# A change to a kernel

A Trainium2 kernel in raw Bass. Each change is traced through the code before it is run; then its result is given, and at the end why.

## The inputs

From the reference program:

~~~python
kernel_name = 'mk_prb_d1_jaxref_r4_88d2cc'
~~~

The reference program's inputs, by name, type and shape:

~~~text
L0_attn_x: float32 [16, 512, 256]
L0_attn_Wq: float32 [256, 256]
L0_attn_Wk: float32 [256, 256]
L0_attn_Wv: float32 [256, 256]
L0_attn_Wo: float32 [256, 256]
L0_attn_qn_w: float32 [16]
L0_attn_kn_w: float32 [16]
L0_ffn_centroids: float32 [8, 256]
L0_ffn_ln_g: float32 [256]
L0_ffn_ln_b: float32 [256]
L0_ffn_w1: float32 [8, 256, 1024]
L0_ffn_b1: float32 [8, 1024]
L0_ffn_w2: float32 [8, 1024, 256]
L0_ffn_b2: float32 [8, 256]
~~~

## The kernel

This version passes the check below. Parts that the changes do not touch are left out, as marked.

~~~python
import numpy as np
import concourse.bass as bass
from concourse import mybir
from contextlib import ExitStack
F32 = mybir.dt.float32
F32R = mybir.dt.float32r
BF16 = mybir.dt.bfloat16
I32 = mybir.dt.int32
U32 = mybir.dt.uint32
ALU = mybir.AluOpType
ACT = mybir.ActivationFunctionType
AX = mybir.AxisListType
B, N, D = 16, 512, 256
H, DH = 16, 16
E, F = 8, 1024
T = B * N
C = T // E
P = 128
NT = T // P
CH = N // P
# ... lines 21 to 23 left out
RMS_EPS = float(np.finfo(np.float32).eps)
LOWEST = float(np.finfo(np.float32).min)
# ... lines 26 to 38 stand in the diff
COLS = NT // PERIODS
# ... lines 40 to 47 left out
def scored(at):
    m = SCORE_FROM + at // 2
    return m if at >= 0 and at % 2 == 0 and m < B else None
# ... lines 51 to 56 stand in the diff
    parts_dram = nc.dram_tensor("parts", (2, 2, 2, P, N), F32, kind="Internal").ap()
    shift_dram = nc.dram_tensor("shifts", (2, 32, P), F32, kind="Internal").ap()
    with ExitStack() as ctx:
        def sb(name, shape, dt=F32):
            return ctx.enter_context(nc.sbuf_tensor(name, shape, dt))
        def ps(name, shape):
            return ctx.enter_context(nc.psum_tensor(name, shape, F32))
        def sem(name):
            return ctx.enter_context(nc.semaphore(name))
# ... lines 66 to 70 left out
        flag = sb("flag", [1, 1], I32)
        eps_rms = sb("eps_rms", [P, 1])
# ... lines 73 to 79 stand in the diff
        rstd = [sb(f"rstd{i}", [P, CH]) for i in range(2)]
# ... lines 81 to 92 left out
        full = sb("full", [P, 2, N])
# ... lines 94 to 100 stand in the diff
        otok = sb("otok", [P, 16, 32])
# ... lines 102 to 108 stand in the diff
        scores = sb("scores", [P, E, NT])
# ... lines 110 to 124 stand in the diff
        gem = sb("gem", [P, CAND])
        gt = sb("gt", [P, NT], BF16)
# ... lines 127 to 139 stand in the diff
        slot_i = sb("slot_i", [P, NT], I32)
        slot_div = sb("slot_div", [P, NT], I32)
# ... lines 142 to 149 stand in the diff
        R = ps("R", [P, N])
# ... lines 151 to 157 stand in the diff
            sem(f"s_{n}") for n in ("proj", "raw", "sq", "ssq", "lg", "rs", "rk", "rq", "full", "hi", "lo", "hi_out", "lo_out"))
# ... lines 159 to 178 stand in the diff
                e.wait_ge(s_stack[u], 192 * nb)
            for i in range(2):
                e.dma_start(parts_dram[u, i, 0], hi[:, i, :].bitcast(F32)).then_inc(s_hi_out, 16)
        def put_lo(e, nb, u):
            e.wait_ge(s_lo, 2 * (2 * nb + u + 1))
            for i in range(2):
                e.dma_start(parts_dram[u, i, 1], lo[:, i, :].bitcast(F32)).then_inc(s_lo_out, 16)
# ... lines 186 to 212 left out
        def sync_program(e):
            load_x(e, 0)
            for n in "qkv":
# ... lines 216 to 225 stand in the diff
            e.wait_ge(c_dve, 1)
            for u in range(2):
                put_hi(e, 0, u)
# ... lines 229 to 257 stand in the diff
                e.wait_ge(s_xT, 2 * m + 1)
# ... lines 259 to 265 stand in the diff
            for d in range(KD):
# ... lines 267 to 271 left out
        def project_qk(e, nb, i):
            u, n = i // 2, "qk"[i % 2]
# ... lines 274 to 279 stand in the diff
                d, (pw, px) = j // 3, PRODUCTS[j % 3]
                ins = e.matmul(W[i % 2][:, :], w[n][pw][:, d, u * P:(u + 1) * P], (xh, xl)[px][nb % 2][:, d, :],
                               start=(j == 0), stop=(j == 5))
# ... lines 283 to 292 stand in the diff
                    d, (px, pw) = j // 3, PRODUCTS[j % 3]
                    ins = e.matmul(W[i][:, c * D:(c + 1) * D], (xh, xl)[px][nb % 2][:, d, at:at + P], w["v"][pw][:, d, :],
                                   start=(j == 0), stop=(j == 5))
            ins.then_inc(s_vp, 1)
# ... lines 297 to 305 stand in the diff
# ... lines 306 to 323 left out
        def weigh(e, t):
            b, u, g, c = t // 16, t // 8 % 2, t // 4 % 2, t % 4
            e.wait_ge(s_exp, 2 * t + 2)
            if t % 16 == 0:
                e.wait_ge(s_v, 2 * b + 2)
            if c == 0 and t:
                e.wait_ge(s_oT, t // 4)
# ... lines 331 to 337 stand in the diff
# ... lines 338 to 346 left out
            e.transpose(S[0][0:32, 0, 0:P], mx[:, :, :, :].rearrange("p a b c -> p (a b c)"), k["ident"][:, :]).then_inc(g_turn, 1)
            e.wait_ge(g_shl, n + 1)
# ... lines 349 to 366 stand in the diff
        def order_tensor(e, i):
            e.wait_ge(r_col, i + 1)
# ... lines 369 to 371 left out
            ins.then_inc(r_order, 1)
        def tensor_program(e):
            e.wait_ge(c_const, 16 * CONSTS)
# ... lines 375 to 394 left out
            for b in range(B):
                nb = b + 1
                for kk in range(PERIODS):
# ... lines 398 to 410 left out
                    if scored(at - 3) is not None:
# ... lines 412 to 423 stand in the diff
                        turn_x(e, scored(at - 2), 1)
# ... lines 425 to 433 left out
        def evict_xT(e, m, d):
            e.wait_ge(s_turn, 2 * m + d + 1)
            if m >= XRING:
                e.wait_ge(s_xl, 2 * (m - XRING) + 2)
            e.activation(xT[m % XRING][:, d, :], R[:, :], ACT.Copy).then_inc(s_xT, 1)
        def inverse_rms(e, nb, u):
            n = 2 * nb + u
            e.wait_ge(s_ssq, n + 1)
            if n:
                e.wait_ge(s_rs, n)
            e.activation(lg[:, :], ssq[:, :], ACT.Ln, bias=eps_rms[:, 0:1], scale=1.0 / DH).then_inc(s_lg, 1)
            e.wait_ge(s_lg, n + 1)
            if nb:
                e.wait_ge(s_rk, 2 * (n - 1))
# ... lines 448 to 459 stand in the diff
                e.wait_ge(s_pv, (n - RING) // 2 + 1)
            e.activation(prob[n % RING][:, :, :], S[n % 2][:, :, :], ACT.Exp).then_inc(s_exp, 1)
        def scalar_program(e):
            e.preload_act_table_set("natural_log_exp_and_others")
            for i, n in enumerate("qkv"):
                e.wait_ge(c_w[n], 16)
                e.activation(w[n][0][:, :, :], land[n], ACT.Copy).then_inc(c_hi, 1)
            evict_xT(e, 0, 0)
# ... lines 468 to 477 stand in the diff
                for kk in range(PERIODS):
                    at = PERIODS * b + kk
                    if scored(at - 2) is not None:
# ... lines 481 to 491 stand in the diff
                    softmax(e, 4 * at + 2)
                    softmax(e, 4 * at + 3)
            for i in range(2):
# ... lines 495 to 505 stand in the diff
                e.wait_ge(s_ln, 6 * (m - 1))
            for c in range(CH):
                ins = e.bn_aggr(mv[m % 2][:, c, :], st[m % 2][:, c, :])
            ins.then_inc(s_mv, 1)
# ... lines 510 to 516 stand in the diff
# ... lines 517 to 519 left out
            e.transpose(sT[:, :, :].rearrange("p c e -> p (c e)"), R[:, 0:P]).then_inc(s_sT, 1)
            e.wait_ge(s_sT, m + 1)
            e.wait_ge(s_ln, 6 * m + 6)
            if m:
                e.wait_ge(s_score, m)
            e.tensor_tensor(sm[:, :, :], sT[:, :, 0:E], rstd2[m % 2][:, :].unsqueeze(2).broadcast_to([P, CH, E]),
                            ALU.mult).then_inc(s_sm, 1)
            e.wait_ge(s_sm, m + 1)
            e.tensor_tensor(scores[:, :, CH * m:CH * (m + 1)].rearrange("p e c -> p c e"), sm[:, :, :],
                            oc[:, :].unsqueeze(1).broadcast_to([P, CH, E]), ALU.add).then_inc(s_score, 1)
        def turn_raw(e, nb, i):
            u, n = i // 2, i % 2
            e.wait_ge(s_proj, 4 * nb + i + 1)
            if nb:
                e.wait_ge(s_full, 2 * nb + u - 1)
            e.transpose(raw[u][:, n, :], W[n][:, :]).then_inc(s_raw, 1)
        def sum_squares(e, nb, u):
            n = 2 * nb + u
            e.wait_ge(s_sq, 2 * n + 2)
            if n:
                e.wait_ge(s_lg, n)
            e.tensor_reduce(ssq[:, :], sq[:, :, :].rearrange("p n (r d) -> p (n r) d", d=DH), AX.X, ALU.add).then_inc(s_ssq, 1)
        def turn_back(e, nb, u):
            n = 2 * nb + u
            e.wait_ge(s_rq, n + 1)
            if n:
                e.wait_ge(s_lo, 2 * n)
            e.transpose(full[:, :, :].rearrange("p n t -> p (n t)"), raw[u][:, :, :].rearrange("p n t -> p (n t)")).then_inc(s_full, 1)
        def copy_v(e, nb, i):
            e.wait_ge(s_vp, 2 * nb + i + 1)
            if nb >= 2:
                e.wait_ge(s_pv, 16 * (nb - 1))
            e.tensor_copy(v[nb % 2][:, 2 * i:2 * i + 2, :, 0:DH],
                          W[i][:, :].rearrange("p (c h d) -> p c h d", c=2, h=H)).then_inc(s_v, 1)
# ... lines 554 to 567 left out
        def shift_vector(e, n):
# ... lines 569 to 573 left out
            e.tensor_scalar(mx[:, :, :, :], mx[:, :, :, :], -1.0, None, ALU.mult).then_inc(g_neg, 1)
# ... lines 575 to 577 left out
# ... lines 578 to 603 stand in the diff
            n = STEPS * ex + i
# ... lines 605 to 693 stand in the diff
                t = COLS * i + j
                e.tensor_scalar(hot_p[i % 2][:, j, :], iota[:, :], slot_p[:, t:t + 1], None, ALU.is_equal)
                ins = e.tensor_scalar(hot_t[i % 2][:, j, :], iota[:, 0:NT], slot_t[:, t:t + 1], tokens[:, t:t + 1],
                                      ALU.is_equal, ALU.mult)
            ins.then_inc(r_col, 1)
        def keep_order(e):
            e.wait_ge(r_order, PERIODS)
            e.tensor_copy(k["order_rows"][:, :], R[:, 0:NT])
        def vector_program(e):
            moments(e, 0)
# ... lines 704 to 709 stand in the diff
                            ALU.mult).then_inc(c_gain, 1)
            e.scalar_tensor_tensor(wq_row[:, :], qk_row[:, 0, :], SCALE, qk_row[:, 1, :], ALU.mult, ALU.mult).then_inc(c_wq, 1)
# ... lines 712 to 714 left out
            e.tensor_scalar(flag[:, :], flag_f[:, :], SAFE_BOUND / DH, None, ALU.is_gt).then_inc(c_flag, 1)
# ... lines 716 to 722 stand in the diff
            ins.then_inc(c_dve, 1)
            e.wait_ge(c_oc, 1)
            e.tensor_copy(oc[:, :], pv[:, 0:E]).then_inc(c_ocs, 1)
# ... lines 726 to 741 left out
            for b in range(B):
                nb = b + 1
                for kk in range(PERIODS):
                    at = PERIODS * b + kk
# ... lines 746 to 766 stand in the diff
                        place(e, ex - 1)
                    if ex is not None and ex < E - 1:
# ... lines 769 to 776 left out
                    if ex == E - 1 and i == 1:
# ... lines 778 to 783 stand in the diff
                        turn_o(e, b, 0)
                    if b and kk == 0:
# ... lines 786 to 793 stand in the diff
        def inverse_std(e, m):
# ... lines 795 to 798 left out
            e.tensor_tensor(veps[i][:, :], mv[i][:, :, 1], k["eps_ln"][:, :], ALU.add).then_inc(s_ln, 1)
# ... lines 800 to 802 left out
            e.tensor_tensor(rstd[i][:, :], veps[i][:, :], k["half"][:, 0:CH], ALU.pow).then_inc(s_ln, 1)
            e.wait_ge(s_ln, n + 2)
            e.tensor_tensor(var2[i][:, :], rstd[i][:, :], rstd[i][:, :], ALU.mult).then_inc(s_ln, 1)
            e.wait_ge(s_ln, n + 3)
            e.tensor_tensor(var2[i][:, :], var2[i][:, :], mv[i][:, :, 1], ALU.mult).then_inc(s_ln, 1)
# ... lines 808 to 811 left out
        def split_x(e, nb):
            src, i = xT[nb % XRING], nb % 2
            e.wait_ge(s_xT, 2 * nb + 2)
            if nb >= 2:
                e.wait_ge(s_vp, 2 * (nb - 1))
            e.tensor_copy(xh[i][:, :, :], src[:, :, :]).then_inc(s_xh, 1)
            e.wait_ge(s_xh, nb + 1)
            for d in range(KD):
                e.tensor_tensor(xl[i][:, d, :], src[:, d, :], xh[i][:, d, :].bitcast(F32), ALU.subtract).then_inc(s_xl, 1)
        def square(e, nb, i):
            u, n = i // 2, i % 2
            e.wait_ge(s_raw, 4 * nb + i + 1)
            if 2 * nb + u:
                e.wait_ge(s_ssq, 2 * nb + u)
            e.tensor_tensor(sq[:, n, :], raw[u][:, n, :], raw[u][:, n, :], ALU.mult).then_inc(s_sq, 1)
        def scale_qk(e, nb, u):
            n = 2 * nb + u
            q, kk = (raw[u][:, i, :].rearrange("p (r d) -> p r d", d=DH) for i in range(2))
            e.wait_ge(s_rs, n + 1)
            e.tensor_tensor(q, q, rs[u][:, 0:32].unsqueeze(2).broadcast_to([P, 32, DH]), ALU.mult).then_inc(s_rk, 1)
            e.tensor_tensor(kk, kk, rs[u][:, 32:64].unsqueeze(2).broadcast_to([P, 32, DH]), ALU.mult).then_inc(s_rk, 1)
            e.wait_ge(s_rk, 2 * n + 1)
            e.tensor_tensor(q, q, wq_row[:, :].unsqueeze(1).broadcast_to([P, 32, DH]), ALU.mult).then_inc(s_rq, 1)
        def split_qk(e, nb, u):
# ... lines 836 to 852 left out
        def split_o(e, b, u):
            n = 2 * b + u
            e.wait_ge(s_on, n + 1)
            if b:
                e.wait_ge(s_wo, 2 * b)
            e.tensor_copy(onh[:, u, :], onf[:, :]).then_inc(s_onh, 1)
            e.wait_ge(s_onh, n + 1)
            e.tensor_tensor(onl[:, u, :], onf[:, :], onh[:, u, :].bitcast(F32), ALU.subtract).then_inc(s_onl, 1)
        def gpsimd_program(e):
# ... lines 862 to 867 left out
            e.affine_select(out=below[:, :], in_=below[:, :], compare_op=ALU.is_ge, fill=0.0,
                            base=-1, pattern=[[1, P]], channel_multiplier=-1).then_inc(c_below, 1)
# ... lines 870 to 884 left out
            split_x(e, 1)
            for b in range(B):
# ... lines 887 to 910 stand in the diff
# ... lines 911 to 915 left out
def experts(nc, a, out, k):
# ... lines 917 to 920 left out
    with ExitStack() as ctx:
        def sb(name, shape, dt=F32):
            return ctx.enter_context(nc.sbuf_tensor(name, shape, dt))
        def sem(name):
            return ctx.enter_context(nc.semaphore(name))
# ... lines 926 to 931 left out
        order = k["order_rows"]
# ... lines 933 to 939 left out
        st = sb("e_st", [P, CH, 6])
        mv = [sb(f"e_mv{u}", [P, CH, 2]) for u in range(2)]
# ... lines 942 to 1107 left out
        def moments(e, n, c):
            if c == 0:
                e.wait_ge(f_g[n % 2], 16 * CH * (n // 2 + 1))
                if n:
                    e.wait_ge(f_mv, n)
            ins = e.bn_stats(st[:, c, :], g[n % 2][:, c, :])
            if c == CH - 1:
                ins.then_inc(f_bn, 1)
# ... lines 1116 to 1255 left out
def kernel(**inputs):
    import concourse.bacc as bacc
    from concourse.bass_utils import run_bass_kernel_spmd
# ... lines 1259 to 1268 stand in the diff
        "wv": on_partitions(i["L0_attn_Wv"].T),
        "wo": on_partitions(i["L0_attn_Wo"].T.reshape(KD, 2, 4, DH, D).transpose(0, 2, 1, 3, 4).reshape(D, D)),
# ... lines 1271 to 1276 left out
        "b2": i["L0_ffn_b2"],
# ... lines 1278 to 1285 stand in the diff
    for name, v in arrays.items():
# ... lines 1287 to 1293 left out
~~~

## The check

Each version is built for the chip and then run in the instruction-level simulator with its race detector on. The run must end, and the outputs must be finite and agree with the reference within bounds. A version can fail by a data race, a semaphore race, a deadlock, NaN or inf, wrong values, a read of memory that it has not written, or a refusal by the build. The simulator fills memory that was never written with NaN and refuses most reads of bytes that still belong to an earlier tile. The race detector takes semaphore waits and drains, with what follows from them, as order. Queue order serves between TensorE's matmuls and transposes, except in the row-tile case below; on another engine it does not order a compute instruction's write after an earlier compute instruction's read, whatever the distance. It also counts as data races, when nothing orders them, two engines on one PSUM bank and 32-partition quadrant, reads included; two matmuls from different row tiles of one tiling mode into one bank and quadrant; and two Pool instructions in which different Q7 cores both read or both write the same 16 partitions, the cores being counted from each operand's start partition. A wait on an engine's compute instruction covers its earlier compute instructions. Most reads of SBUF or PSUM bytes last written under another tensor's name are refused, padding included.

## Change 1, to the kernel above

~~~diff
--- before.py
+++ after.py
@@ -26,13 +26,22 @@
 SCALE = DH ** -0.5
 SAFE_BOUND = 60.0
 BITS = 3
-STEPS = -(-32 // BITS)
 CAND = 2 ** BITS - 1
+LOW_BITS = 14
+HIGH_STEPS = (32 - LOW_BITS) // BITS
+LOW_STEPS = -(-LOW_BITS // BITS)
+STEPS = HIGH_STEPS + LOW_STEPS
+UNIT = 2.0 ** (LOW_BITS + 1)
+START = -2.0 ** (31 - LOW_BITS) * UNIT
+TAKEN = -2.0 ** 21 * UNIT
+STEP = [UNIT * 2.0 ** (BITS * i) for i in reversed(range(HIGH_STEPS))] + [2.0 ** (BITS * i) for i in reversed(range(LOW_STEPS))]
 PRODUCTS = ((0, 0), (0, 1), (1, 0))
 HS = 32
 PERIODS = 8
 RING = 6
 XRING = 10
+XB = 3
+VW = DH + 1
 SCORE_FROM = 2
 ROUTE = 32
 ROUNDS = STEPS + 1
@@ -51,6 +60,16 @@
 def routed(at):
     ex, i = divmod(at - ROUTE, ROUNDS)
     return (ex, i) if 0 <= ex < E else (None, None)
+def qk_at(nb, i):
+    if nb == 1:
+        return i
+    return PERIODS * (nb - 2) + 6 + i if i < 2 else PERIODS * (nb - 1) + i - 2
+def v_at(nb, i):
+    return 4 + i if nb == 1 else PERIODS * (nb - 1) + 2 + i
+def squares_at(nb, u):
+    return qk_at(nb, 1) + 2 if u == 0 else PERIODS * (nb - 1) + 5
+def back_at(nb, u):
+    return squares_at(nb, u) + 2
 def attention_and_routing(nc, a, out, k):
     x_batch = a["x"].rearrange("b (c p) d -> b p c d", p=P)
     out_batch = out.rearrange("(b c p) d -> b p c d", c=CH, p=P)
@@ -73,7 +92,7 @@
         cent = sb("cent", [P, KD, E])
         centg = sb("centg", [P, KD, 32])
         oc = sb("oc", [P, E])
-        xb = [sb(f"xb{i}", [P, CH, D]) for i in range(2)]
+        xb = [sb(f"xb{i}", [P, CH, D]) for i in range(XB)]
         st = [sb(f"st{i}", [P, CH, 6]) for i in range(2)]
         mv = [sb(f"mv{i}", [P, CH, 2]) for i in range(2)]
         veps = [sb(f"veps{i}", [P, CH]) for i in range(2)]
@@ -94,7 +113,7 @@
         hi = sb("hi", [P, 2, N], F32R)
         lo = sb("lo", [P, 2, N], F32R)
         stack = {n: [sb(f"st{n}{u}", [P, 4, N], F32R) for u in range(2)] for n in "qk"}
-        v = [sb(f"v{i}", [P, CH, H, 32]) for i in range(2)]
+        v = [sb(f"v{i}", [P, CH, H, VW]) for i in range(2)]
         prob = [sb(f"prob{i}", [P, 2, N]) for i in range(RING)]
         oT = [sb(f"oT{i}", [P, 16, 32]) for i in range(2)]
         rden = [sb(f"rden{i}", [P, 16]) for i in range(2)]
@@ -102,7 +121,7 @@
         onf = sb("onf", [P, N])
         onh = sb("onh", [P, 2, N], F32R)
         onl = sb("onl", [P, 2, N], F32R)
-        ao = sb("ao", [P, 2, D])
+        ao = [sb(f"ao{i}", [P, 2, D]) for i in range(2)]
         mx = sb("mx", [P, 4, 2, CH])
         sh = [sb(f"sh{i}", [32, P], F32R) for i in range(2)]
         shf = sb("shf", [32, P])
@@ -110,15 +129,8 @@
         tokens = sb("tokens", [P, NT])
         ones_h = sb("ones_h", [P, P], BF16)
         below = sb("below", [P, P], BF16)
-        cand_bits = sb("cand_bits", [P, STEPS, CAND], I32)
-        steps_f = sb("steps_f", [P, STEPS])
-        zc = sb("zc", [P, CAND], I32)
-        sgn = sb("sgn", [P, CAND], I32)
-        thr = sb("thr", [P, CAND], I32)
-        zcur = sb("zcur", [P, 1], I32)
-        mask = sb("mask", [P, 1], I32)
-        best = sb("best", [P, 1], I32)
-        zadd = sb("zadd", [P, 1], U32)
+        cand = sb("cand", [P, STEPS, CAND])
+        best = sb("best", [P, 1])
         digit = sb("digit", [P, 1])
         ge = sb("ge", [P, CAND, NT], BF16)
         part_cnt = sb("part_cnt", [P, CAND], BF16)
@@ -127,13 +139,12 @@
         gt_cnt = sb("gt_cnt", [P, 1], BF16)
         eq = sb("eq", [P, NT], BF16)
         need = sb("need", [P, 1])
-        cols = sb("cols", [P, NT])
         zero = sb("zero", [P, NT])
-        csum = sb("csum", [P, NT])
+        csum = sb("csum", [P, 1 + NT])
         rank = sb("rank", [P, NT])
         tie = sb("tie", [P, NT])
         sel = sb("sel", [P, NT], BF16)
-        sel_i = sb("sel_i", [P, NT], I32)
+        taken = sb("taken", [P, NT])
         sel_last = sb("sel_last", [P, NT], BF16)
         rank_last = sb("rank_last", [P, NT])
         slot = sb("slot", [P, NT])
@@ -142,8 +153,6 @@
         slot_p = sb("slot_p", [P, NT])
         slot_t = sb("slot_t", [P, NT])
         iota = sb("iota", [P, P])
-        base = sb("base", [P, 1])
-        lowest = sb("lowest", [P, 1])
         S = [ps(f"S{i}", [P, 2, N]) for i in range(2)]
         pv = ps("pv", [P, N])
         W = [ps(f"W{i}", [P, N]) for i in range(2)]
@@ -151,7 +160,7 @@
         c_w = {n: sem(f"c_load_{n}") for n in "qkvo"}
         c_const, c_hi, c_lo, c_wq, c_flag, c_gain, c_offb, c_oc, c_ocs, c_dve, c_pool, c_below = (
             sem(f"c_{n}") for n in ("const", "hi", "lo", "wq", "flag", "gain", "offb", "oc", "ocs", "dve", "pool", "below"))
-        s_x = [sem(f"s_x{i}") for i in range(2)]
+        s_x = [sem(f"s_x{i}") for i in range(XB)]
         s_bn, s_mv, s_ln, s_xn, s_turn, s_xT, s_sc, s_sT, s_sm, s_score, s_xh, s_xl = (
             sem(f"s_{n}") for n in ("bn", "mv", "ln", "xn", "turn", "xT", "sc", "sT", "sm", "score", "xh", "xl"))
         s_proj, s_raw, s_sq, s_ssq, s_lg, s_rs, s_rk, s_rq, s_full, s_hi, s_lo, s_hi_out, s_lo_out = (
@@ -159,20 +168,25 @@
         s_stack = [sem(f"s_stack{u}") for u in range(2)]
         s_vp, s_v, s_qk, s_exp, s_pv, s_oT, s_rden, s_otok, s_on, s_onh, s_onl, s_wo, s_ao = (
             sem(f"s_{n}") for n in ("vp", "v", "qk", "exp", "pv", "oT", "rden", "otok", "on", "onh", "onl", "wo", "ao"))
-        s_out = sem("s_out")
+        s_out = [sem(f"s_out{i}") for i in range(2)]
         g_mm, g_red, g_neg, g_turn, g_shf, g_shh, g_shl, g_out, g_in = (
             sem(f"g_{n}") for n in ("mm", "red", "neg", "turn", "shf", "shh", "shl", "out", "in"))
-        r_init, r_thr, r_ge, r_pc, r_cnt, r_dg, r_za, r_z, r_ch, r_tie, r_rank, r_place, r_col, r_order = (
-            sem(f"r_{n}") for n in ("init", "thr", "ge", "pc", "cnt", "dg", "za", "z", "ch", "tie", "rank", "place", "col", "order"))
+        r_split, r_key, r_ge, r_pc, r_cnt, r_dg, r_best, r_ch, r_tie, r_sel, r_rank, r_place, r_last, r_col, r_order = (
+            sem(f"r_{n}") for n in ("split", "key", "ge", "pc", "cnt", "dg", "best", "ch", "tie", "sel", "rank", "place", "last",
+                                    "col", "order"))
         land = {n: xT[6 + i][:, 0, :].rearrange("p (d f) -> p d f", d=KD) for i, n in enumerate("qkvo")}
         offb = sq[:, 0, 0:KD * P].rearrange("p (d f) -> p d f", d=KD)
         hot_p = [raw[i][:, :, :].rearrange("p n t -> p (n t)").rearrange("p (t q) -> p t q", t=COLS) for i in range(2)]
         hot_t = [sq[:, i, :].rearrange("p (t q) -> p t q", t=COLS) for i in range(2)]
-        CONSTS = 9
+        word = xb[0][:, 0:2, :].rearrange("p c d -> p (c d)").bitcast(I32)
+        part = xb[1][:, 0:2, :].rearrange("p c d -> p (c d)").bitcast(I32)
+        low = xb[2][:, 0:2, :].rearrange("p c d -> p (c d)").rearrange("p (e t) -> p e t", e=E)
+        high_key, low_key = R[:, 5 * NT:6 * NT], R[:, 6 * NT:7 * NT]
+        CONSTS = 8
         def load_x(e, m):
-            if m >= 2:
-                e.wait_ge(s_turn, 2 * (m - 2) + 2)
-            e.dma_start(xb[m % 2][:, :, :], x_batch[m]).then_inc(s_x[m % 2], 16)
+            if m >= XB:
+                e.wait_ge(s_turn, 2 * (m - XB) + 2)
+            e.dma_start(xb[m % XB][:, :, :], x_batch[m]).then_inc(s_x[m % XB], 16)
         def put_hi(e, nb, u):
             e.wait_ge(s_hi, 2 * nb + u + 1)
             if nb:
@@ -216,10 +230,11 @@
                 e.dma_start(land[n], a[f"w{n}"]).then_inc(c_w[n], 16)
             for dst, src in ((k["ident"][:, :], a["ident"]), (qk_row[:, :, :], a["qk_row"]), (cent[:, :, :], a["centroids"]),
                              (k["gain"][:, :], a["ln_g"]), (k["offset"][:, :], a["ln_b"]), (tokens[:, :], a["tokens"]),
-                             (cand_bits[:, :, :], a["cand_bits"]), (steps_f[:, :], a["steps_f"]), (iota[:, :], a["iota"])):
+                             (cand[:, :, :], a["cand"]), (iota[:, :], a["iota"])):
                 e.dma_start(dst, src).then_inc(c_const, 16)
             load_x(e, 1)
             e.dma_start(land["o"], a["wo"]).then_inc(c_w["o"], 16)
+            load_x(e, 2)
             e.wait_ge(c_flag, 2)
             needed = e.value_load(flag[0:1, 0:1], min_val=0, max_val=1)
             e.wait_ge(c_pool, 1)
@@ -229,29 +244,22 @@
                 put_lo(e, 0, u)
                 if u == 0:
                     get_stack(e, 0, 0)
-            load_x(e, 2)
             for b in range(B):
                 nb = b + 1
                 with e.If(needed > 0):
                     shift_sync(e, 2 * b, 0)
+                if b:
+                    put_hi(e, b, 1)
+                    put_lo(e, b, 1)
                 get_stack(e, b, 1)
-                for m in (4 * b + 3, 4 * b + 4):
-                    if m < B:
-                        load_x(e, m)
                 with e.If(needed > 0):
                     shift_sync(e, 2 * b + 1, 1)
-                if 4 * b + 5 < B:
-                    load_x(e, 4 * b + 5)
                 if nb < B:
                     put_hi(e, nb, 0)
                     put_lo(e, nb, 0)
                     get_stack(e, nb, 0)
-                if 4 * b + 6 < B:
-                    load_x(e, 4 * b + 6)
-                if nb < B:
-                    put_hi(e, nb, 1)
-                    put_lo(e, nb, 1)
-            e.wait_ge(s_out, 32 * B)
+            for i in range(2):
+                e.wait_ge(s_out[i], 16 * B)
         def turn_x(e, m, d):
             e.wait_ge(s_xn, m + 1)
             if d:
@@ -259,7 +267,7 @@
             elif m:
                 e.wait_ge(s_sT, m)
             for c in range(CH):
-                ins = e.transpose(R[:, c * P:(c + 1) * P], xb[m % 2][:, c, d * P:(d + 1) * P], k["ident"][:, :])
+                ins = e.transpose(R[:, c * P:(c + 1) * P], xb[m % XB][:, c, d * P:(d + 1) * P], k["ident"][:, :])
             ins.then_inc(s_turn, 1)
         def score_x(e, m):
             e.wait_ge(s_xT, 2 * m + 2)
@@ -274,6 +282,8 @@
             e.wait_ge(s_xl, 2 * nb + 2)
             if i >= 2:
                 e.wait_ge(s_raw, 4 * nb + i - 1)
+            elif nb >= 3:
+                e.wait_ge(s_ao, 2 * (nb - 3) + i + 1)
             elif nb:
                 e.wait_ge(s_v, 2 * (nb - 1) + i + 1)
             for j in range(6):
@@ -283,10 +293,7 @@
             ins.then_inc(s_proj, 1)
         def project_v(e, nb, i):
             e.wait_ge(s_xl, 2 * nb + 2)
-            if nb >= 2:
-                e.wait_ge(s_ao, 2 * (nb - 2) + i + 1)
-            else:
-                e.wait_ge(s_raw, 4 * nb + 3 + i)
+            e.wait_ge(s_raw, 4 * nb + 3 + i)
             for c in range(2):
                 at = (2 * i + c) * P
                 for j in range(6):
@@ -297,9 +304,7 @@
         def project_o(e, b, i):
             e.wait_ge(s_onl, 2 * b + 2)
             if b + 2 < B:
-                e.wait_ge(s_raw, 4 * (b + 2) + 3 + i)
-            elif b + 2 == B:
-                e.wait_ge(s_v, 2 * (B - 1) + i + 1)
+                e.wait_ge(s_v, 2 * (b + 2) + i + 1)
             else:
                 e.wait_ge(s_ao, 2 * (b - 1) + i + 1)
             for c in range(2):
@@ -331,7 +336,7 @@
             if t == 0:
                 e.wait_ge(c_ocs, 1)
             for j in range(4):
-                ins = e.matmul(pv[32 * j:32 * j + 32, :], v[b % 2][:, c, 8 * u + 4 * g + j, :],
+                ins = e.matmul(pv[32 * j:32 * j + VW, :], v[b % 2][:, c, 8 * u + 4 * g + j, :],
                                prob[(2 * t + j // 2) % RING][:, j % 2, :], start=(c == 0), stop=(c == 3))
             ins.then_inc(s_pv, 1)
         def shift_tensor(e, n, u):
@@ -349,18 +354,18 @@
             e.wait_ge(g_in, 64 * (n + 1))
         def route_tensor(e, ex, i):
             if i == 0 and ex:
-                e.wait_ge(r_ch, 19 * (ex - 1) + 11)
+                e.wait_ge(r_sel, ex)
                 e.matmul(R[:, NT:2 * NT], below[:, :], sel[:, :], start=True, stop=True)
                 e.matmul(R[:, 2 * NT:3 * NT], ones_h[:, :], sel[:, :], start=True, stop=True).then_inc(r_rank, 1)
             if ex == E - 1:
-                e.wait_ge(r_place, 1)
+                e.wait_ge(r_last, 1)
                 e.matmul(R[:, 3 * NT:4 * NT], below[:, :], sel_last[:, :], start=True, stop=True)
                 e.matmul(R[:, 4 * NT:5 * NT], ones_h[:, :], sel_last[:, :], start=True, stop=True).then_inc(r_rank, 1)
             elif i < STEPS:
                 e.wait_ge(r_pc, STEPS * ex + i + 1)
                 e.matmul(R[:, 0:CAND], ones_h[:, :], part_cnt[:, :], start=True, stop=True).then_inc(r_cnt, 1)
             else:
-                e.wait_ge(r_ch, 19 * ex + 3)
+                e.wait_ge(r_ch, 3 * ex + 3)
                 e.matmul(R[:, 0:1], ones_h[:, :], gt_cnt[:, :], start=True, stop=True)
                 e.matmul(R[:, NT:2 * NT], below[:, :], eq[:, :], start=True, stop=True)
                 e.matmul(R[:, 2 * NT:3 * NT], ones_h[:, :], eq[:, :], start=True, stop=True).then_inc(r_tie, 1)
@@ -412,12 +417,15 @@
                         score_x(e, scored(at - 3))
                     heads(e, b, 4 * kk + 2)
                     heads(e, b, 4 * kk + 3)
-                    if nb < B and kk < 4:
-                        project_qk(e, nb, kk)
+                    for m in (nb, nb + 1):
+                        for i in range(4):
+                            if m < B and qk_at(m, i) == at:
+                                project_qk(e, m, i)
+                    for i in range(2):
+                        if nb < B and v_at(nb, i) == at:
+                            project_v(e, nb, i)
                     if b and kk in (4, 5):
                         project_o(e, b - 1, kk - 4)
-                    if nb < B and kk >= 6:
-                        project_v(e, nb, kk - 6)
                     if scored(at - 1) is not None:
                         turn_x(e, scored(at - 1), 0)
                     if scored(at - 2) is not None:
@@ -448,12 +456,12 @@
             e.activation(rs[u][:, :], lg[:, :], ACT.Exp, scale=-0.5).then_inc(s_rs, 1)
         def evict_o(e, b, i):
             e.wait_ge(s_wo, 2 * b + i + 1)
-            if b or i:
-                e.wait_ge(s_out, 16 * (2 * b + i))
-            e.activation(ao[:, :, :].rearrange("p c d -> p (c d)"), W[i][:, :], ACT.Copy).then_inc(s_ao, 1)
+            if b:
+                e.wait_ge(s_out[i], 16 * b)
+            e.activation(ao[i][:, :, :].rearrange("p c d -> p (c d)"), W[i][:, :], ACT.Copy).then_inc(s_ao, 1)
         def put_out(e, b, i):
             e.wait_ge(s_ao, 2 * b + i + 1)
-            e.dma_start(out_batch[b][:, 2 * i:2 * i + 2, :], ao[:, :, :]).then_inc(s_out, 16)
+            e.dma_start(out_batch[b][:, 2 * i:2 * i + 2, :], ao[i][:, :, :]).then_inc(s_out[i], 16)
         def softmax(e, n):
             e.wait_ge(s_qk, n + 1)
             if n >= RING:
@@ -468,10 +476,12 @@
             evict_xT(e, 0, 1)
             e.wait_ge(c_w["o"], 16)
             e.activation(w["o"][0][:, :, :], land["o"], ACT.Copy).then_inc(c_hi, 1)
+            load_x(e, 3)
             e.wait_ge(c_dve, 1)
             inverse_rms(e, 0, 0)
             evict_xT(e, 1, 0)
             evict_xT(e, 1, 1)
+            load_x(e, 4)
             inverse_rms(e, 0, 1)
             for b in range(B):
                 nb = b + 1
@@ -481,11 +491,14 @@
                         evict_xT(e, scored(at - 2), 0)
                     if scored(at - 3) is not None:
                         evict_xT(e, scored(at - 3), 1)
+                        if scored(at - 3) + XB < B:
+                            load_x(e, scored(at - 3) + XB)
                     if b and kk in (5, 6):
                         evict_o(e, b - 1, kk - 5)
                     softmax(e, 4 * at)
-                    if nb < B and kk in (3, 5):
-                        inverse_rms(e, nb, kk // 4)
+                    for u in range(2):
+                        if nb < B and squares_at(nb, u) + 1 == at:
+                            inverse_rms(e, nb, u)
                     softmax(e, 4 * at + 1)
                     if b and kk in (5, 6):
                         put_out(e, b - 1, kk - 5)
@@ -495,11 +508,11 @@
                 evict_o(e, B - 1, i)
                 put_out(e, B - 1, i)
         def moments(e, m):
-            e.wait_ge(s_x[m % 2], 16 * (m // 2 + 1))
+            e.wait_ge(s_x[m % XB], 16 * (m // XB + 1))
             if m >= 2:
                 e.wait_ge(s_mv, m - 1)
             for c in range(CH):
-                ins = e.bn_stats(st[m % 2][:, c, :], xb[m % 2][:, c, :])
+                ins = e.bn_stats(st[m % 2][:, c, :], xb[m % XB][:, c, :])
             ins.then_inc(s_bn, 1)
             e.wait_ge(s_bn, m + 1)
             if m >= 2:
@@ -510,7 +523,7 @@
         def norm_x(e, m):
             e.wait_ge(s_ln, 6 * m + 2)
             for c in range(CH):
-                ins = e.tensor_scalar(xb[m % 2][:, c, :], xb[m % 2][:, c, :], mv[m % 2][:, c, 0:1], rstd[m % 2][:, c:c + 1],
+                ins = e.tensor_scalar(xb[m % XB][:, c, :], xb[m % XB][:, c, :], mv[m % 2][:, c, 0:1], rstd[m % 2][:, c:c + 1],
                                       ALU.subtract, ALU.mult)
             ins.then_inc(s_xn, 1)
         def keep_score(e, m):
@@ -578,26 +591,40 @@
             e.tensor_copy(sh[0][:, :], shf[:, :]).then_inc(g_shh, 1)
             e.wait_ge(g_shh, n + 1)
             e.tensor_tensor(sh[1][:, :], shf[:, :], sh[0][:, :].bitcast(F32), ALU.subtract).then_inc(g_shl, 1)
+        def split_scores(e):
+            words = scores[:, :, :].rearrange("p e t -> p (e t)")
+            e.wait_ge(s_score, B)
+            e.tensor_scalar(word, words.bitcast(I32), 31, 1, ALU.arith_shift_right, ALU.logical_shift_right).then_inc(r_split, 1)
+            e.wait_ge(r_split, 1)
+            e.tensor_tensor(word, word, words.bitcast(I32), ALU.bitwise_xor).then_inc(r_split, 1)
+            e.wait_ge(r_split, 2)
+            e.tensor_scalar(part, word, LOW_BITS, None, ALU.arith_shift_right).then_inc(r_split, 1)
+            e.wait_ge(r_split, 3)
+            e.tensor_scalar(words, part, UNIT, None, ALU.mult).then_inc(r_split, 1)
+            e.tensor_scalar(word, word, 2 ** LOW_BITS - 1, None, ALU.bitwise_and).then_inc(r_split, 1)
+            e.wait_ge(r_split, 5)
+            e.tensor_copy(low[:, :, :].rearrange("p e t -> p (e t)"), word).then_inc(r_split, 1)
         def ask(e, ex, i):
             n = STEPS * ex + i
             if i == 0:
                 if ex == 0:
-                    e.wait_ge(s_score, B)
+                    e.wait_ge(r_split, 6)
                 else:
-                    e.wait_ge(r_ch, 19 * (ex - 1) + 12)
-                e.memset(zcur[:, :], -2 ** 31).then_inc(r_init, 1)
-                e.wait_ge(r_init, 5 * ex + 1)
-                e.tensor_tensor(zc[:, :], zcur[:, :].broadcast_to([P, CAND]), cand_bits[:, i, :], ALU.bitwise_xor).then_inc(r_init, 1)
-                e.wait_ge(r_init, 5 * ex + 2)
-                e.tensor_scalar(sgn[:, :], zc[:, :], 31, 1, ALU.arith_shift_right, ALU.logical_shift_right).then_inc(r_init, 1)
-                e.wait_ge(r_init, 5 * ex + 3)
-                e.tensor_tensor(thr[:, :], zc[:, :], sgn[:, :], ALU.bitwise_xor).then_inc(r_thr, 1)
+                    e.wait_ge(r_sel, 2 * ex)
+                e.scalar_tensor_tensor(high_key, taken[:, :], TAKEN, scores[:, ex, :], ALU.mult, ALU.add).then_inc(r_key, 1)
+                e.memset(best[:, :], START).then_inc(r_key, 1)
+                e.wait_ge(r_key, 4 * ex + 2)
+            elif i == HIGH_STEPS:
+                e.wait_ge(r_best, n)
+                e.scalar_tensor_tensor(low_key, high_key, best[:, 0:1], low[:, ex, :], ALU.subtract, ALU.add).then_inc(r_key, 1)
+                e.wait_ge(r_key, 4 * ex + 3)
+                e.memset(best[:, :], 0.0).then_inc(r_key, 1)
+                e.wait_ge(r_key, 4 * ex + 4)
             else:
-                e.wait_ge(r_z, n)
-                e.tensor_tensor(thr[:, :], best[:, :].broadcast_to([P, CAND]), cand_bits[:, i, :], ALU.bitwise_xor).then_inc(r_thr, 1)
-            e.wait_ge(r_thr, n + 1)
-            e.tensor_tensor(ge[:, :, :], scores[:, ex, :].unsqueeze(1).broadcast_to([P, CAND, NT]),
-                            thr[:, :].bitcast(F32).unsqueeze(2).broadcast_to([P, CAND, NT]), ALU.is_ge).then_inc(r_ge, 1)
+                e.wait_ge(r_best, n)
+            key = high_key if i < HIGH_STEPS else low_key
+            e.scalar_tensor_tensor(ge[:, :, :], key.unsqueeze(1).broadcast_to([P, CAND, NT]), best[:, 0:1],
+                                   cand[:, i, :].unsqueeze(2).broadcast_to([P, CAND, NT]), ALU.subtract, ALU.is_ge).then_inc(r_ge, 1)
             e.wait_ge(r_ge, n + 1)
             e.tensor_reduce(part_cnt[:, :], ge[:, :, :], AX.X, ALU.add).then_inc(r_pc, 1)
         def answer(e, ex, i):
@@ -605,89 +632,62 @@
             e.wait_ge(r_cnt, n + 1)
             e.tensor_scalar(gem[:, :], R[:, 0:CAND], float(C), None, ALU.is_ge, ALU.add, accum_out=digit[:, :]).then_inc(r_dg, 1)
             e.wait_ge(r_dg, n + 1)
-            e.tensor_scalar(zadd[:, :], digit[:, :], steps_f[:, i:i + 1], None, ALU.mult).then_inc(r_za, 1)
-            e.wait_ge(r_za, n + 1)
-            if i:
-                e.tensor_tensor(best[:, :], best[:, :], zadd[:, :].bitcast(I32), ALU.bitwise_xor).then_inc(r_z, 1)
-            else:
-                e.tensor_tensor(zcur[:, :], zcur[:, :], zadd[:, :].bitcast(I32), ALU.bitwise_xor).then_inc(r_init, 1)
-                e.wait_ge(r_init, 5 * ex + 4)
-                e.tensor_scalar(mask[:, :], zcur[:, :], 31, 1, ALU.arith_shift_right, ALU.logical_shift_right).then_inc(r_init, 1)
-                e.wait_ge(r_init, 5 * ex + 5)
-                e.tensor_tensor(best[:, :], zcur[:, :], mask[:, :], ALU.bitwise_xor).then_inc(r_z, 1)
+            e.scalar_tensor_tensor(best[:, :], digit[:, :], STEP[i], best[:, :], ALU.mult, ALU.add).then_inc(r_best, 1)
         def choose(e, ex):
-            n = 19 * ex
-            at = best[:, :].bitcast(F32).broadcast_to([P, NT])
-            e.wait_ge(r_z, STEPS * (ex + 1))
-            e.tensor_tensor(gt[:, :], scores[:, ex, :], at, ALU.is_gt).then_inc(r_ch, 1)
-            e.tensor_tensor(eq[:, :], scores[:, ex, :], at, ALU.is_equal).then_inc(r_ch, 1)
+            n = 3 * ex
+            e.wait_ge(r_best, STEPS * (ex + 1))
+            e.tensor_scalar(gt[:, :], low_key, best[:, 0:1], None, ALU.is_gt).then_inc(r_ch, 1)
+            e.tensor_scalar(eq[:, :], low_key, best[:, 0:1], None, ALU.is_equal).then_inc(r_ch, 1)
             e.wait_ge(r_ch, n + 1)
             e.tensor_reduce(gt_cnt[:, :], gt[:, :], AX.X, ALU.add).then_inc(r_ch, 1)
         def choose_ties(e, ex):
-            n = 19 * ex
             e.wait_ge(r_tie, ex + 1)
-            e.tensor_scalar(need[:, :], R[:, 0:1], -1.0, float(C), ALU.mult, ALU.add).then_inc(r_ch, 1)
-            e.tensor_copy(cols[:, :], R[:, 2 * NT:3 * NT]).then_inc(r_ch, 1)
-            e.wait_ge(r_ch, n + 5)
-            e.tensor_tensor_scan(csum[:, :], cols[:, :], zero[:, :], 0.0, ALU.add, ALU.add).then_inc(r_ch, 1)
-            e.wait_ge(r_ch, n + 6)
-            e.tensor_tensor(csum[:, :], csum[:, :], cols[:, :], ALU.subtract).then_inc(r_ch, 1)
-            e.wait_ge(r_ch, n + 7)
-            e.tensor_tensor(rank[:, :], R[:, NT:2 * NT], csum[:, :], ALU.add).then_inc(r_ch, 1)
-            e.wait_ge(r_ch, n + 8)
-            e.scalar_tensor_tensor(tie[:, :], rank[:, :], need[:, 0:1], eq[:, :], ALU.is_lt, ALU.mult).then_inc(r_ch, 1)
-            e.wait_ge(r_ch, n + 9)
-            e.tensor_tensor(sel[:, :], gt[:, :], tie[:, :], ALU.add).then_inc(r_ch, 1)
-            e.wait_ge(r_ch, n + 10)
-            e.tensor_copy(sel_i[:, :], sel[:, :]).then_inc(r_ch, 1)
-            e.wait_ge(r_ch, n + 11)
-            e.copy_predicated(scores[:, :, :], sel_i[:, :].unsqueeze(1).broadcast_to([P, E, NT]),
-                              lowest[:, :].unsqueeze(1).broadcast_to([P, E, NT])).then_inc(r_ch, 1)
+            e.tensor_scalar(need[:, :], R[:, 0:1], -1.0, float(C), ALU.mult, ALU.add).then_inc(r_place, 1)
+            e.tensor_tensor_scan(csum[:, 1:1 + NT], R[:, 2 * NT:3 * NT], zero[:, :], 0.0, ALU.add, ALU.add).then_inc(r_place, 1)
+            e.wait_ge(r_place, 8 * ex + 2)
+            e.tensor_tensor(rank[:, :], R[:, NT:2 * NT], csum[:, 0:NT], ALU.add).then_inc(r_place, 1)
+            e.wait_ge(r_place, 8 * ex + 3)
+            e.scalar_tensor_tensor(tie[:, :], rank[:, :], need[:, 0:1], eq[:, :], ALU.is_lt, ALU.mult).then_inc(r_place, 1)
+            e.wait_ge(r_place, 8 * ex + 4)
+            e.tensor_tensor(sel[:, :], gt[:, :], tie[:, :], ALU.add).then_inc(r_sel, 1)
+            e.wait_ge(r_sel, 2 * ex + 1)
+            e.tensor_tensor(taken[:, :], taken[:, :], sel[:, :], ALU.add).then_inc(r_sel, 1)
         def place(e, ex):
-            n = 19 * ex
+            n = 8 * ex + 4
             if ex + 1 < E - 1:
                 e.wait_ge(r_cnt, STEPS * (ex + 1) + 1)
             else:
                 e.wait_ge(r_rank, E)
-            e.tensor_copy(cols[:, :], R[:, 2 * NT:3 * NT]).then_inc(r_ch, 1)
-            e.wait_ge(r_ch, n + 13)
-            e.tensor_tensor_scan(csum[:, :], cols[:, :], zero[:, :], 0.0, ALU.add, ALU.add).then_inc(r_ch, 1)
-            e.wait_ge(r_ch, n + 14)
-            e.tensor_tensor(csum[:, :], csum[:, :], cols[:, :], ALU.subtract).then_inc(r_ch, 1)
-            e.wait_ge(r_ch, n + 15)
-            e.tensor_tensor(rank[:, :], R[:, NT:2 * NT], csum[:, :], ALU.add).then_inc(r_ch, 1)
-            e.wait_ge(r_ch, n + 16)
-            e.scalar_tensor_tensor(rank[:, :], rank[:, :], base[:, 0:1], sel[:, :], ALU.add, ALU.mult).then_inc(r_ch, 1)
-            e.wait_ge(r_ch, n + 17)
-            e.tensor_tensor(slot[:, :], slot[:, :], rank[:, :], ALU.add).then_inc(r_ch, 1)
-            e.tensor_scalar(base[:, :], base[:, :], float(C), None, ALU.add).then_inc(r_ch, 1)
+            e.tensor_tensor_scan(csum[:, 1:1 + NT], R[:, 2 * NT:3 * NT], zero[:, :], 0.0, ALU.add, ALU.add).then_inc(r_place, 1)
+            e.wait_ge(r_place, n + 1)
+            e.tensor_tensor(rank[:, :], R[:, NT:2 * NT], csum[:, 0:NT], ALU.add).then_inc(r_place, 1)
+            e.wait_ge(r_place, n + 2)
+            e.scalar_tensor_tensor(rank[:, :], rank[:, :], float(C * ex), sel[:, :], ALU.add, ALU.mult).then_inc(r_place, 1)
+            e.wait_ge(r_place, n + 3)
+            e.tensor_tensor(slot[:, :], slot[:, :], rank[:, :], ALU.add).then_inc(r_place, 1)
         def rest(e):
-            e.wait_ge(r_ch, 19 * (E - 2) + 12)
-            e.tensor_scalar(sel_last[:, :], scores[:, E - 1, :], lowest[:, 0:1], None, ALU.is_gt).then_inc(r_place, 1)
+            e.wait_ge(r_sel, 2 * (E - 1))
+            e.tensor_scalar(sel_last[:, :], taken[:, :], -1.0, 1.0, ALU.mult, ALU.add).then_inc(r_last, 1)
         def place_rest(e):
             e.wait_ge(r_rank, E)
-            e.wait_ge(r_ch, 19 * (E - 1))
-            e.tensor_copy(cols[:, :], R[:, 4 * NT:5 * NT]).then_inc(r_place, 1)
-            e.wait_ge(r_place, 2)
-            e.tensor_tensor_scan(csum[:, :], cols[:, :], zero[:, :], 0.0, ALU.add, ALU.add).then_inc(r_place, 1)
-            e.wait_ge(r_place, 3)
-            e.tensor_tensor(csum[:, :], csum[:, :], cols[:, :], ALU.subtract).then_inc(r_place, 1)
-            e.wait_ge(r_place, 4)
-            e.tensor_tensor(rank_last[:, :], R[:, 3 * NT:4 * NT], csum[:, :], ALU.add).then_inc(r_place, 1)
-            e.wait_ge(r_place, 5)
-            e.scalar_tensor_tensor(rank_last[:, :], rank_last[:, :], base[:, 0:1], sel_last[:, :], ALU.add, ALU.mult).then_inc(r_place, 1)
-            e.wait_ge(r_place, 6)
-            e.tensor_tensor(slot_i[:, :], slot[:, :], rank_last[:, :], ALU.add).then_inc(r_place, 1)
-            e.wait_ge(r_place, 7)
-            e.tensor_scalar(slot_div[:, :], slot_i[:, :], P.bit_length() - 1, None, ALU.logical_shift_right).then_inc(r_place, 1)
-            e.tensor_scalar(slot_i[:, :], slot_i[:, :], P - 1, None, ALU.bitwise_and).then_inc(r_place, 1)
-            e.wait_ge(r_place, 8)
-            e.tensor_copy(slot_t[:, :], slot_div[:, :]).then_inc(r_place, 1)
-            e.wait_ge(r_place, 9)
-            e.tensor_copy(slot_p[:, :], slot_i[:, :]).then_inc(r_place, 1)
+            e.wait_ge(r_place, 8 * (E - 1))
+            e.tensor_tensor_scan(csum[:, 1:1 + NT], R[:, 4 * NT:5 * NT], zero[:, :], 0.0, ALU.add, ALU.add).then_inc(r_last, 1)
+            e.wait_ge(r_last, 2)
+            e.tensor_tensor(rank_last[:, :], R[:, 3 * NT:4 * NT], csum[:, 0:NT], ALU.add).then_inc(r_last, 1)
+            e.wait_ge(r_last, 3)
+            e.scalar_tensor_tensor(rank_last[:, :], rank_last[:, :], float(C * (E - 1)), sel_last[:, :], ALU.add, ALU.mult).then_inc(r_last, 1)
+            e.wait_ge(r_last, 4)
+            e.tensor_tensor(slot_i[:, :], slot[:, :], rank_last[:, :], ALU.add).then_inc(r_last, 1)
+            e.wait_ge(r_last, 5)
+            e.tensor_scalar(slot_div[:, :], slot_i[:, :], P.bit_length() - 1, None, ALU.logical_shift_right).then_inc(r_last, 1)
+            e.tensor_scalar(slot_i[:, :], slot_i[:, :], P - 1, None, ALU.bitwise_and).then_inc(r_last, 1)
+            e.wait_ge(r_last, 6)
+            e.tensor_copy(slot_t[:, :], slot_div[:, :]).then_inc(r_last, 1)
+            e.wait_ge(r_last, 7)
+            e.tensor_copy(slot_p[:, :], slot_i[:, :]).then_inc(r_last, 1)
         def order_columns(e, i):
             if i == 0:
-                e.wait_ge(r_place, 11)
+                e.wait_ge(r_last, 9)
             if i >= 2:
                 e.wait_ge(r_order, i - 1)
             for j in range(COLS):
@@ -704,6 +704,7 @@
             norm_x(e, 0)
             e.wait_ge(c_const, 16 * CONSTS)
             e.memset(centg[:, :, :], 0.0).then_inc(c_gain, 1)
+            e.memset(pv[:, :], 0.0)
             e.tensor_copy(offb, k["offset"][:, :].unsqueeze(2).broadcast_to([P, KD, P])).then_inc(c_offb, 1)
             e.wait_ge(c_gain, 1)
             e.tensor_tensor(centg[:, :, 0:E], cent[:, :, :], k["gain"][:, :].unsqueeze(2).broadcast_to([P, KD, E]),
@@ -716,7 +717,7 @@
             for i, n in enumerate("qkvo"):
                 e.wait_ge(c_hi, i + 1)
                 e.tensor_tensor(w[n][1][:, :, :], land[n], w[n][0][:, :, :].bitcast(F32), ALU.subtract).then_inc(c_lo, 1)
-            for t, val in ((eps_rms, RMS_EPS), (lowest, LOWEST), (base, 0.0), (slot, 0.0), (zero, 0.0), (ones_h, 1.0)):
+            for t, val in ((eps_rms, RMS_EPS), (slot, 0.0), (taken, 0.0), (csum, 0.0), (zero, 0.0), (ones_h, 1.0)):
                 e.memset(t[:, :], val)
             for u in range(2):
                 ins = e.memset(stack["q"][u][:, :, :].bitcast(F32), 0.0)
@@ -746,21 +747,9 @@
                     if kk % 4 == 0:
                         with e.If(needed > 0):
                             shift_vector(e, 2 * b + kk // 4)
-                    if nb < B and 1 <= kk <= 4:
-                        turn_raw(e, nb, kk - 1)
-                    if b and kk == 0:
-                        copy_v(e, b, 1)
-                    if nb < B and kk == 7:
-                        copy_v(e, nb, 0)
-                    if nb < B and kk in (4, 6):
-                        turn_back(e, nb, kk // 6)
-                    if scored(at) is not None:
-                        moments(e, scored(at))
-                    if scored(at - 1) is not None:
-                        norm_x(e, scored(at - 1))
-                    if scored(at - 3) is not None:
-                        keep_score(e, scored(at - 3))
                     ex, i = routed(at)
+                    if at == ROUTE:
+                        split_scores(e)
                     if ex is not None and i == 0 and ex:
                         choose_ties(e, ex - 1)
                     if ex is not None and i == 1 and ex:
@@ -778,6 +767,22 @@
                         place_rest(e)
                     if nb == B:
                         order_columns(e, kk)
+                    for m in (nb, nb + 1):
+                        for i in range(4):
+                            if m < B and qk_at(m, i) + 1 == at:
+                                turn_raw(e, m, i)
+                    if scored(at) is not None:
+                        moments(e, scored(at))
+                    if scored(at - 1) is not None:
+                        norm_x(e, scored(at - 1))
+                    if scored(at - 3) is not None:
+                        keep_score(e, scored(at - 3))
+                    for u in range(2):
+                        if nb < B and squares_at(nb, u) == at:
+                            sum_squares(e, nb, u)
+                    for i in range(2):
+                        if nb < B and v_at(nb, i) + 1 == at:
+                            copy_v(e, nb, i)
                     if b and kk == 1:
                         turn_o(e, b - 1, 1)
                     if kk == 5:
@@ -786,8 +791,9 @@
                         denominators(e, b - 1, 3)
                     if kk in (2, 4, 6):
                         denominators(e, b, kk // 2 - 1)
-                    if nb < B and kk in (2, 4):
-                        sum_squares(e, nb, kk // 4)
+                    for u in range(2):
+                        if nb < B and back_at(nb, u) == at:
+                            turn_back(e, nb, u)
             denominators(e, B - 1, 3)
             turn_o(e, B - 1, 1)
             keep_order(e)
@@ -887,24 +893,29 @@
                 nb = b + 1
                 for kk in range(PERIODS):
                     at = PERIODS * b + kk
+                    if scored(at) is not None:
+                        inverse_std(e, scored(at))
+                    for m in (nb, nb + 1):
+                        for i in range(4):
+                            if m < B and qk_at(m, i) + 1 == at:
+                                square(e, m, i)
                     if b and kk == 0:
                         divide(e, b - 1, 3)
-                    if nb < B and 1 <= kk <= 4:
-                        square(e, nb, kk - 1)
-                    if scored(at) is not None:
-                        inverse_std(e, scored(at))
-                    if b + 2 < B and kk == 0:
-                        split_x(e, b + 2)
-                    if b and kk == 2:
-                        split_o(e, b - 1, 1)
-                    if nb < B and kk in (3, 5):
-                        scale_qk(e, nb, kk // 4)
-                    if nb < B and kk in (4, 6):
-                        split_qk(e, nb, kk // 6)
+                        split_o(e, b - 1, 0)
+                    for u in range(2):
+                        if nb < B and squares_at(nb, u) + 1 == at:
+                            scale_qk(e, nb, u)
+                    if nb < B and (back_at(nb, 0) + 1 == at):
+                        split_qk(e, nb, 0)
                     if kk in (2, 4, 6):
                         divide(e, b, kk // 2 - 1)
-                    if kk == 7:
-                        split_o(e, b, 0)
+                    if b and kk == 3:
+                        split_o(e, b - 1, 1)
+                    if b + 2 < B and kk == 5:
+                        split_x(e, b + 2)
+                    if nb < B and back_at(nb, 1) == at:
+                        split_qk(e, nb, 1)
+            split_o(e, B - 1, 0)
             divide(e, B - 1, 3)
             split_o(e, B - 1, 1)
         with nc.Block() as block:
@@ -1259,10 +1270,7 @@
     def on_partitions(w):
         return w.reshape(-1, P, w.shape[-1]).transpose(1, 0, 2)
     i = {n: np.asarray(v) for n, v in inputs.items()}
-    shifts = [BITS * s for s in range(STEPS)][::-1]
-    beyond = 0xff7fffff
-    cand = np.array([[(c + 1) << s if (c + 1) << s < 2 ** 32 else beyond for c in range(CAND)] for s in shifts],
-                    np.uint32).view(np.int32)
+    cand = np.array([[(c + 1) * s for c in range(CAND)] for s in STEP], np.float32)
     arrays = {
         "x": i["L0_attn_x"],
         "wq": on_partitions(i["L0_attn_Wq"].T), "wk": on_partitions(i["L0_attn_Wk"].T),
@@ -1278,8 +1286,7 @@
         "ident": np.eye(P, dtype=np.float32),
         "tokens": (np.arange(NT)[None, :] * P + np.arange(P)[:, None]).astype(np.float32),
         "iota": np.broadcast_to(np.arange(P, dtype=np.float32)[None], (P, P)),
-        "cand_bits": np.broadcast_to(cand[None], (P, STEPS, CAND)),
-        "steps_f": np.broadcast_to(np.array([2.0 ** s for s in shifts], np.float32)[None], (P, STEPS)),
+        "cand": np.broadcast_to(cand[None], (P, STEPS, CAND)),
     }
     nc = bacc.Bacc("TRN2", target_bir_lowering=False, num_devices=1)
     maps, aps = {}, {}
~~~

### Trace

1. The diff in order.
- Constants: 32 key bits become `HIGH_STEPS` plus `LOW_STEPS`; `XB = 3`, `VW = 17`; new schedule functions `qk_at`, `v_at`, `squares_at`, `back_at`.
- Buffers: `xb` gets three slots, `v` narrows to 17, `ao` doubles; `cand`, `taken` and a wider `csum` replace the integer threshold buffers.
- Semaphores: `s_x` has three, `s_out` two; `r_split`, `r_key`, `r_best`, `r_sel`, `r_last` are new.
- Aliases: `word`, `part`, `low` in `xb`; `high_key`, `low_key` in PSUM `R`. `CONSTS` is 8.
- Sync and scalar programs: `load_x`, `put_hi`, `put_lo` move; `put_out` is per slot.
- TensorE: `turn_x` by `XB`, `project_*` waits, `weigh` width, `route_tensor` waits, loop placement.
- Vector: `split_scores`, `ask`, `answer`, `choose`, `choose_ties`, `place`, `rest`, `place_rest`, memsets, loop order.
- GpSimd: order of `square`, `divide`, `split_*`. Host: the `cand` array.

2. Constants. HIGH_STEPS = 18 // 3 = 6 and LOW_STEPS = ceil(14/3) = 5, so STEPS is 11 and ROUNDS 12. Routing spans at = 32 to 127, ending at ex = 7, i = 11. The loads that increment `c_const` number ident, qk_row, centroids, ln_g, ln_b, tokens, cand, iota: 8, equal to `CONSTS`.

3. Key arithmetic. `part` lies in [-2^17, 2^17) and is scaled by 2^15, which is exact in fp32. `TAKEN` is -2^36; sums remain multiples of 2^15 with about 21 significant bits, so exact. `low_key` is a multiple of 2^15 plus 14 low bits; the five low digits reach 2^15 - 1, so lower or higher high parts stay below or above. The values look right.

4. Projection schedule: does W deadlock or collide? For nb=1, qk is at 0..3 and v at 4, 5. For nb=2, qk is at 6, 7, 8, 9 and v at 10, 11. `project_qk(2,0)` waits s_v >= 3, given by `copy_v(1,0)` at 5. For nb=3, at 14, it waits s_ao >= 1; `project_o(0,0)` runs at 12 after s_v >= 5 from `copy_v(2,0)` at 11, and `evict_o` follows at 13. The waits progress.

5. Raw and full buffers. squares_at(1,·) = 3, 5, back_at = 5, 7. `turn_raw(2,0)` at 7 precedes `turn_back(1,1)` on the Vector queue, but waits only s_full >= 3, given by n=2 at 5. `square(2,2)` at 9 waits s_ssq >= 5 from `sum_squares(2,0)`, placed after `turn_raw(2,2)` in that period. No cycle there.

6. Is anything read that was not written? `v` is used at VW = 17 columns, so `weigh` leaves PSUM rows 17 to 31 of each quadrant unwritten; `e.memset(pv[:, :], 0.0)` supplies them before the matmul for `oc`, in the same tensor name. `csum` column 0 is zeroed by the `(csum, 0.0)` entry, and `taken` likewise. `word`, `part` and `low` are views of `xb`, so the name is kept, and s_score >= B follows the last transposes. Closed.

7. Operands. `low_key` reads `high_key` from PSUM and `low` from SBUF; `ge` reads one PSUM key and `cand`; `rank` reads `R` and `csum`. Each has one PSUM tensor input, which the Trainium skill's PSUM page permits, and the PSUM writes of the keys are fp32.

8. x ring. `load_x(m)` for m >= 3 waits s_turn >= 2(m-3)+2, which is the second transpose of the slot's former batch. `load_x(3)` stands after `evict_xT(0,1)`. Slots 0, 1, 2 have separate semaphores counted in sixteens. `ao[i]` waits s_out[i] >= 16b, the previous batch's store. Fine.

9. GpSimd order. `split_o(b-1,0)` follows `divide(b-1,3)` at kk=0; `turn_o(b-1,1)` comes on Vector at kk=1, and the denominators it needs precede. At the tail `split_o(B-1,0)` comes first, its `turn_o` being at kk=5 of the last batch. No circular wait appears.

10. `route_tensor` for i == 0: `e.wait_ge(r_sel, ex)`. Per expert, `choose_ties` increments r_sel twice: `sel` at 2ex+1 and `taken` at 2ex+2. For ex=1 the wait is 1: `sel` of expert 0 is written. For ex=2 the wait is 2, while `sel` of expert 1 is only written at r_sel = 3. So the value 2 was reached during expert 0's `choose_ties`. For ex=6 the wait is 6, and `sel` of expert 5 is at 11.

11. Does another wait hold TensorE for ex=2? Its previous work is `route_tensor(1, 11)`, waiting r_ch >= 6, set by `gt_cnt`. It then issues the tie matmuls with r_tie. Vector's `choose_ties(1)` starts after r_tie >= 2 and runs need, scan, rank, tie, then `sel`. TensorE meanwhile needs only older counts from the routing chain; `heads` work lies between, waiting on exponentials and not on `sel`. Nothing orders `matmul(... below, sel ...)` after the write of `sel`, and its output R[:, 64:128] overwrites what `rank` reads.

12. PSUM bank of the keys. `R` is [128, 512] fp32, 2 KiB, one bank. `high_key` is columns 320 to 383. At ex=1, `ask` waits r_sel >= 2, then writes `high_key` and reads it in `ge`. TensorE's rank matmuls into R[:, 64:192] need r_sel >= 1 only, and the next TensorE wait, r_pc, comes after them. Nothing in `ask` waits for r_rank, and the rank matmuls wait for nothing after `ask`. Thus the Vector key write and reads, and TensorE's rank write, touch one bank and the same quadrants unordered. The Trainium skill's PSUM page says disjoint columns still collide, so differing columns do not close it. The earlier form kept `scores` in SBUF for this comparison.

13. Forecast. The values, operands and remaining waits hold up. The missing order in steps 11 and 12 concerns accesses present for every later expert, with no wait in either direction, so the race detector should flag it on reaching the second expert. Wrong values would come behind that. The expected failure is a data race on `sel` and the `R` bank.

Verdict before the run: it fails with a data race (chance of passing: 4 in 100).

### Result

The version failed with a data race.

~~~text
PsumBankConflict: PSUM bank conflict (core 0): PE WRITE(R) and the earlier DVE READ(R) both use PSUM bank 7, partitions 0-31, and nothing orders them: the earlier instruction is DVE instruction #445 and engine PE is only synchronized with DVE instructions through #441.
Prior Instruction I-11373 : DVE TensorScalarPtr wait:S[r_key]>=6 out=[dt.bfloat16@ge_set:[[448, 128], [1, 448]]] in=[dt.float32@R_set+320:[[512, 128], [0, 7], [1, 64]], dt.float32@best_set:[[1, 128], [1, 1]], dt.float32@cand_set:[[77, 128], [1, 7], [0, 64]]] op0=AluOpType.subtract reverse0=False op1=AluOpType.is_ge reverse1=False apply_transpose=False is_tensor_scalar_addr=False is_scalar_tensor_tensor=True is_tensor_tensor_scan=False negate_second_output=False  update:S[r_ge]++1
Current Instruction I-3812 :  PE Matmult wait:S[r_sel]>=1 out=[dt.float32@R_set+64:[[512, 128], [1, 64]]] in=[dt.bfloat16@sel_set:[[64, 128], [1, 64]], dt.bfloat16@below_set:[[128, 128], [1, 128]]] start_tensor_calc=True stop_tensor_calc=True tile_size=(128, 128) tile_position=(0, 0) 
~~~

## Trying a fix

Step 12 found it: I-3812 waits `r_sel` >= 1, while I-11373, `ge` at `r_key` >= 6, reads bank 7. Rank matmuls need `r_pc`; step 10's count needs doubling. Likewise, no printed wait orders `order_columns(1)` writing `raw[1]` after `turn_back(15, 1)` reads it; `s_full` can.

~~~diff
--- before.py
+++ after.py
@@ -355,5 +355,7 @@
         def route_tensor(e, ex, i):
             if i == 0 and ex:
-                e.wait_ge(r_sel, ex)
+                e.wait_ge(r_sel, 2 * ex)
+                if ex < E - 1:
+                    e.wait_ge(r_pc, STEPS * ex + 1)
                 e.matmul(R[:, NT:2 * NT], below[:, :], sel[:, :], start=True, stop=True)
                 e.matmul(R[:, 2 * NT:3 * NT], ones_h[:, :], sel[:, :], start=True, stop=True).then_inc(r_rank, 1)
@@ -689,4 +691,5 @@
             if i == 0:
                 e.wait_ge(r_last, 9)
+                e.wait_ge(s_full, 2 * B)
             if i >= 2:
                 e.wait_ge(r_order, i - 1)
~~~

`r_pc` follows the key write and `ge`, and TensorE already needed that count for its next matmul; `ask` needs no rank result, so no cycle arises. `place` still waits for `r_cnt`, after the rank matmuls. The last expert has no `ask`, so `r_sel` suffices there. `s_full` reaches 32 before `order_columns(0)`. The remaining risk is a later fault hidden in left-out lines or in the values. Chance of passing: 80 in 100.

The patched version passed the check.

The run confirms the new order in the simulator; the patched version was not run on a chip. It cures the fault: the rank matmuls now follow `ge`, and `r_pc` was due before TensorE's next matmul anyway. `2 * ex` also awaits `taken`; 2·ex − 1 would do. "`place` still waits for `r_cnt`" is false for `place(6)`, which waits for `r_rank`. The `s_full` wait rests on a guess at left-out lines, and no run shows it was needed.

## Why change 1 failed

The message applies the rule that the Trainium skill's PSUM page states: two engines on one bank and quadrant at once collide even at disjoint columns, so each such pair needs an order, from a wait or from what follows from waits. Before the change, the comparison read `scores` in SBUF, and the wait on `r_ch` at 19·(ex − 1) + 11 came after the write of `sel`.

That page gives error 1004 and wrong data, so a run on a chip would go wrong where the accesses overlap; this was not tried.

The trace in hindsight. The forecast of a data race was right. Step 12 decided it and holds: it named the pair that the message prints. Step 13 is too wide where it puts step 11's accesses at every later expert: at ex = 1 the wait for `sel` is right, so there only the bank was left unordered.

Step 10's stale threshold is a second fault in the code: its first wrong wait is at ex = 2. The run stopped at ex = 1, so it did not show this fault. The patched version removes it too, since `2 * ex` includes the write of that `sel`. Step 11 rested partly on left-out TensorE lines for the work in between. The patched version settles the doubts of steps 4 to 9 for the simulator only.

To carry over. When a change moves a Vector operand into a PSUM bank that TensorE also writes, check that waits order every matmul into that bank and quadrant, before or after, against the new reads and writes, whatever columns they use. When a semaphore's increments per round change, recount each threshold against the increment it means.
